# A change to a kernel

A Trainium2 kernel in raw Bass. Each change is traced through the code before it is run; then its result is given, and at the end why.

## The inputs

From the reference program:

~~~python
kernel_name = 'mk_adj_resnorm_d2_adj_r2_df4b3c'
_drawn_inputs = setup_inputs
def setup_inputs(seed: int=0):
    np.random.seed(seed)
    _w = jnp.asarray
    def _rec_inputs():
        import jax
        import jax.numpy as jnp
        _gk = jax.random.key(seed)
        x = -0.0002928 + 1 * jax.random.normal(jax.random.fold_in(_gk, 1), (4096, 256), jnp.float32)
        _a = jax.random.bernoulli(jax.random.fold_in(_gk, 2), 0.00195312, (4096, 4096))
        adj = _a.astype(jnp.int32)
        return (x, adj)
    x, adj = _rec_inputs()
    def _L0_gnn_setup():
        import jax, jax.numpy as jnp
        import numpy as np
        EPS = 1e-08
        key = jax.random.key(seed)
        k1, k2, k3 = jax.random.split(key, 3)
        N, IN_DIM, OUT_DIM = (4096, 256, 256)
        h = jax.random.normal(k1, (N, IN_DIM), dtype=jnp.float32)
        adj = jax.random.randint(k2, (N, N), 0, 2, dtype=jnp.int32)
        W = jax.random.normal(k3, (OUT_DIM, IN_DIM), dtype=jnp.float32) * (1.0 / np.sqrt(IN_DIM))
        return {'h': h, 'adj': adj, 'W': W}
    _L0_gnn_all = _L0_gnn_setup()
    _L0_gnn_in = {k: v for k, v in _L0_gnn_all.items() if k in ('W',)}
    del _L0_gnn_all
    def _L1_gnn_setup():
        import jax, jax.numpy as jnp
        import numpy as np
        N, D_IN, D_OUT = (4096, 256, 256)
        key = jax.random.key(seed)
        ks = jax.random.split(key, 8)
        scale_in = 1.0 / np.sqrt(D_IN)
        scale_cat = 1.0 / np.sqrt(2 * D_OUT)
        return {'x': jax.random.normal(ks[0], (N, D_IN), dtype=jnp.float32), 'adj': jax.random.randint(ks[1], (N, N), 0, 2, dtype=jnp.int32), 'W_self': jax.random.uniform(ks[2], (D_IN, D_OUT), jnp.float32, -scale_in, scale_in), 'b_self': jax.random.uniform(ks[3], (D_OUT,), jnp.float32, -scale_in, scale_in), 'W_nb': jax.random.uniform(ks[4], (D_IN, D_OUT), jnp.float32, -scale_in, scale_in), 'b_nb': jax.random.uniform(ks[5], (D_OUT,), jnp.float32, -scale_in, scale_in), 'W_comb': jax.random.uniform(ks[6], (2 * D_OUT, D_OUT), jnp.float32, -scale_cat, scale_cat), 'b_comb': jax.random.uniform(ks[7], (D_OUT,), jnp.float32, -scale_cat, scale_cat)}
    _L1_gnn_all = _L1_gnn_setup()
    _L1_gnn_in = {k: v for k, v in _L1_gnn_all.items() if k in ('W_self', 'b_self', 'W_nb', 'b_nb', 'W_comb', 'b_comb')}
    del _L1_gnn_all
    return {'x': x, 'adj': adj, 'L0_gnn_W': _L0_gnn_in['W'], 'L1_gnn_W_self': _L1_gnn_in['W_self'], 'L1_gnn_b_self': _L1_gnn_in['b_self'], 'L1_gnn_W_nb': _L1_gnn_in['W_nb'], 'L1_gnn_b_nb': _L1_gnn_in['b_nb'], 'L1_gnn_W_comb': _L1_gnn_in['W_comb'], 'L1_gnn_b_comb': _L1_gnn_in['b_comb']}
def setup_inputs(seed=0):
    import zlib
    import numpy as np
    out = dict(_drawn_inputs(seed))
    spreads = {}
    factors = {'L1_gnn_b_self': 6.224, 'L1_gnn_b_nb': 5.27, 'L1_gnn_b_comb': 3.169}
    for name, (base, spread) in spreads.items():
        noise = np.random.default_rng([zlib.crc32(name.encode()), seed]).standard_normal(out[name].shape)
        drawn = base * np.exp(spread * noise) if base else spread * noise
        out[name] = jnp.asarray(drawn.astype(out[name].dtype))
    for name, factor in factors.items():
        out[name] = (out[name] * factor).astype(out[name].dtype)
    return out
~~~

## The kernel

This version passes the check below. Parts that the changes do not touch are left out, as marked.

~~~python
import concourse.bass as bass
from concourse import mybir
from contextlib import ExitStack
import math
N, D, P = 4096, 256, 128
KD = D // P
NT = N // P
SUB = 4
SW = SUB * P
NS = N // SW
BITS = 8
# ... lines 12 to 18 stand in the diff
EPS_LN = 1e-5
SIM_SCALE = 1024.0
VAL_TOP = 8192.0
X1_SCALE = 2048.0
MASK_ONE = 2.0
EXP_BIAS = -1.0 + 13.0 * math.log(2.0)
def gnn_kernel(nc, x, adj, w0, w_self, b_self, w_nb, b_nb, w_comb, b_comb, out):
    f32, f16, bf16 = mybir.dt.float32, mybir.dt.float16, mybir.dt.bfloat16
    u16, u8, i32 = mybir.dt.uint16, mybir.dt.uint8, mybir.dt.int32
    ALU, ACT, AX = mybir.AluOpType, mybir.ActivationFunctionType, mybir.AxisListType
    ds = bass.ds
    ctx = ExitStack()
    with ctx:
        def sb(name, shape, dt):
            return ctx.enter_context(nc.sbuf_tensor(name, shape, dt))
        def sem(name):
            return ctx.enter_context(nc.semaphore(name))
        X = sb("X", [P, NT, D], f32)
        similar = sb("similar", [P, 2, KD, N], f16)
# ... lines 38 to 47 stand in the diff
        M1 = sb("M1", [P, KD, D], f32)
        M2 = sb("M2", [P, KD, D], f32)
        bias = sb("bias", [P, D], f32)
        ident32 = sb("ident32", [P, P], f32)
# ... lines 52 to 58 stand in the diff
        mixed = sb("mixed", [P, SUB, D], f32)
        minus_half = sb("minus_half", [P, SUB], f32)
# ... lines 61 to 67 stand in the diff
        mean_sum, mean_gap, gap2, squares, mean = (
            sb(n, [P, SUB], f32) for n in ("mean_sum", "mean_gap", "gap2", "squares", "mean"))
        rstd = sb("rstd", [P, SUB], f32)
        stage = sb("stage", [P, SUB, D], f32)
        Wh = words[:, :, :, :].rearrange("p s c w -> p (s c w)").bitcast(f32).rearrange(
            "p (t d) -> p t d", d=D)
        wst = Ph[:, :, :, :].rearrange("p q k w -> p (q k w)").bitcast(f32).rearrange(
# ... lines 75 to 77 left out
        wstT = Pl[:, :, :, :].rearrange("p q k w -> p (q k w)").bitcast(f32).rearrange(
# ... lines 79 to 83 left out
        xT = mask_flat[:, 0:4 * SW].bitcast(f32).rearrange("p (t k n) -> p t k n", t=SUB, k=KD)
        unit = mask_flat[:, 4 * SW:8 * SW].bitcast(f16).rearrange("p (h t d) -> p h t d", h=2, t=SUB)
        mask16 = mask_flat.bitcast(f16).rearrange("p (b w) -> p b w", w=SW)
        mask_pairs = mask_flat.bitcast(f16).rearrange("p (q w) -> p q w", w=2 * SW)
        x1s = values
        late = similar[:, :, :, :].rearrange("p h k n -> p (h k n)").bitcast(f32)
        aggT = late[:, 0:1024].rearrange("p (k n) -> p k n", k=KD)
        x1T = late[:, 1024:2048].rearrange("p (t k n) -> p t k n", t=SUB, k=KD)
        feat = late[:, 2048:3072].rearrange("p (t d) -> p t d", d=D)
        result = late[:, 3072:4096].rearrange("p (t d) -> p t d", d=D)
        ps = ctx.enter_context(nc.psum_tensor("ps", [P, 8, 512], f32))
        ps_flat = ps[:, :, :].rearrange("p b w -> p (b w)")
# ... lines 96 to 101 stand in the diff
        w_t, w_tc = sem("w_transposed"), sem("w_copied")
        bc_done, fused, fused_copied = sem("bias_columns"), sem("weights_fused"), sem("fused_copied")
        xt_done, xt_copied = sem("x_transposed"), sem("x_copied")
        wh_done, wh_copied, sq_done = sem("wh_done"), sem("wh_copied"), sem("squares_done")
        n2_done, rn_done = sem("norm2_done"), sem("rnorm_done")
        unit_hi, unit_done = sem("unit_high"), sem("unit_done")
        ut_done, ut_copied = sem("unit_transposed"), sem("unit_copied")
        top_done, max_done, all_max, scale_done, vscale_done = (
# ... lines 110 to 122 stand in the diff
        deg_sum, deg_max, rdeg_done = sem("deg_sum"), sem("deg_max"), sem("rdeg_done")
        x1_hi, x1_split = sem("x1_high"), sem("x1_split")
        mask_ready, mask_used = sem("mask_ready"), sem("mask_used")
        agg_copied = sem("agg_copied")
        x1t_done, x1t_copied = sem("x1_transposed"), sem("x1t_copied")
        feat_done, feat_b, feat_sum, feat_res = (
            sem("features_done"), sem("features_biased"), sem("features_summed"), sem("features_residual"))
        stored = sem("stored")
        block = ctx.enter_context(nc.Block())
# ... lines 132 to 149 stand in the diff
                sp.wait_ge(ln_done, NS + s + 1)
                sp.dma_start(out[ds(s * SW, SW), :].rearrange("(t p) d -> p t d", p=P),
                             result).then_inc(stored, 16)
            sp.wait_ge(ln_done, NS)
            stage_x1(0)
            with sp.Fori(1, NS) as s:
                sp.wait_ge(x1t_done, s)
# ... lines 157 to 159 left out
            sp.wait_ge(stored, 16 * NS)
        @block.gpsimd
        def _(pool):
            for t in (ident32, ident16, identb, diag2):
# ... lines 164 to 166 left out
            nc.gpsimd.memset(exp_bias[:], EXP_BIAS).then_inc(pool_step, 1)
# ... lines 168 to 181 left out
            with pool.Fori(0, 2 * NS) as at:
                pool.wait_ge(var_done, at + 1)
# ... lines 184 to 186 left out
        def _(pe):
# ... lines 188 to 207 left out
            def transpose_x(g):
                since(pe, xt_copied, g)
                pe.wait_ge(staged, 16 * g + 16)
                for t in range(SUB):
                    for k in range(KD):
                        at = (t * KD + k) * P
# ... lines 214 to 224 left out
            def transpose_unit(g):
                pe.wait_ge(unit_done, g + 1)
                since(pe, ut_copied, g)
                dst = ps_flat[:, 3072:4096].bitcast(f16)
                for h in range(2):
                    for k in range(KD):
                        for t in range(SUB):
                            at = (h * KD + k) * SW + t * P
                            last = nc.tensor.transpose(dst[:, at:at + P], unit[:, h, t, k * P:(k + 1) * P],
                                                       ident16[:])
# ... lines 235 to 239 left out
            with pe.Fori(1, NS - 1) as g:
                transpose_x(g + 1)
                project(g)
                transpose_unit(g - 1)
# ... lines 244 to 274 stand in the diff
                                         start=False, stop=False, skip_group_check=True)
                        last = nc.tensor.matmul(out_ps[:, t, 0:D + 1], lo, row[:, 0:D + 1],
# ... lines 277 to 284 stand in the diff
                                                   row_words[:, t, c * P:(c + 1) * P], identb[:])
                last.then_inc(words_t, 1)
            def attention_tile(s, begin):
                transpose_words(s)
                if begin:
                    pe.wait_ge(ut_copied, NS)
                    pe.wait_ge(vl_done, NS)
                else:
                    attend(s - 1, NC - 1, UNITS - 2)
                pe.wait_ge(words_stored, s + 1)
                similarities(s, 0, 0)
                if not begin:
                    attend(s - 1, NC - 1, UNITS - 1)
                similarities(s, 0, 1)
                for q in range(2, UNITS):
                    similarities(s, 0, q)
                    attend(s, 0, q - 2)
                with pe.Fori(1, NC) as c:
# ... lines 303 to 313 stand in the diff
                for b in range(BITS):
                    pe.wait_ge(mask_ready, BITS * (NC * s + c) + b + 1)
                    for k in range(KD):
                        for h in range(2):
                            jb = NC * b + c
                            at = (LOW if h else 0) + k * P
                            last = nc.tensor.matmul(ps[:, k, :],
                                                    x1s[:, ds(jb, 1), at:at + P].rearrange("p o n -> p (o n)"),
                                                    mask16[:, b, :],
                                                    start=first and b == 0 and h == 0,
                                                    stop=end and b == BITS - 1 and h == 1, skip_group_check=True)
                    last.then_inc(mask_used, 1)
            def transpose_x1(s):
                since(pe, x1t_copied, s)
                pe.wait_ge(staged, 16 * (NS + s + 1))
                for t in range(SUB):
                    for k in range(KD):
                        at = 1024 + (t * KD + k) * P
# ... lines 332 to 347 left out
            def layer_tile(s, begin):
# ... lines 349 to 355 left out
                else:
                    pe.wait_ge(x1_split, NC)
# ... lines 358 to 366 left out
        def _(act):
            def rows(w):
                return w.rearrange("(k p) d -> p k d", p=P)
            for dst, w in ((w0_in, w0), (wself_in, w_self), (wnb_in, w_nb)):
                act.dma_start(dst, rows(w)).then_inc(w_in, 16)
# ... lines 372 to 378 left out
            nc.scalar.copy(wstT[:, 2:6, :], ps[:, 1:3, :].rearrange("p i (k d) -> p (i k) d", k=KD)).then_inc(w_tc, 1)
            act.wait_ge(fused, 1)
            nc.scalar.copy(M1[:, :, :], ps[:, 3, :].rearrange("p (k d) -> p k d", k=KD))
            nc.scalar.copy(M2[:, :, :], ps[:, 4, :].rearrange("p (k d) -> p k d", k=KD)).then_inc(fused_copied, 1)
            def keep_wh(g):
                act.wait_ge(wh_done, g + 1)
                wh = Wh[:, ds(g * SUB, SUB), :]
                nc.scalar.copy(wh, ps_flat[:, 1024:2048].rearrange("p (t d) -> p t d", d=D)).then_inc(wh_copied, 1)
                act.wait_ge(wh_copied, g + 1)
                for t in range(SUB):
                    last = nc.scalar.activation(sign_junk[:, t * D:(t + 1) * D],
                                                Wh[:, ds(g * SUB + t, 1), :].rearrange("p o d -> p (o d)"),
                                                ACT.Square, accum_out=norm2[:, ds(g * SUB + t, 1)])
                last.then_inc(sq_done, 1)
            def keep_unit(g):
                act.wait_ge(ut_done, g + 1)
# ... lines 395 to 408 stand in the diff
            act.wait_ge(x_first, 16)
            stage_x(0)
            act.wait_ge(x_rest, 16)
            stage_x(1)
            stage_x(2)
            keep_wh(0)
            with act.Fori(1, NS - SUB - 1) as g:
                stage_x(g + 2)
                keep_wh(g)
                keep_unit(g - 1)
            with act.Fori(NS - SUB - 1, NS - 2) as g:
# ... lines 420 to 431 stand in the diff
            act.wait_ge(vscale_done, 1)
# ... lines 433 to 464 stand in the diff
                nc.scalar.mul(aggT[:, 0, :], ps[:, 0, :], 1.0 / (MASK_ONE * X1_SCALE)).then_inc(agg_copied, 1)
                act.wait_ge(x1t_done, s + 1)
                nc.scalar.copy(x1T, ps_flat[:, 1024:2048].rearrange("p (t k n) -> p t k n", t=SUB, k=KD)).then_inc(
                    x1t_copied, 1)
        @block.vector
        def _(dve):
            dve.wait_ge(w_t, 1)
            nc.vector.tensor_copy(w0T, ps[:, 0, :].rearrange("p (k d) -> p k d", k=KD))
            dve.wait_ge(wc_in, 16 * 6)
            dve.wait_ge(consts, 1)
            for k in range(2 * KD):
                last = nc.vector.tensor_scalar(bcast[:, k, :], ident32[:], 0.0, bcol[:, k:k + 1], ALU.mult, ALU.add)
            last.then_inc(bc_done, 1)
            dve.wait_ge(fused, 1)
            nc.vector.tensor_tensor(out=bias[:], in0=ps[:, 5, 0:D], in1=bcomb_in, op=ALU.add).then_inc(
                fused_copied, 1)
            nc.vector.memset(values[:, :, D:D + 2], 1.0)
            def copy_xt(g):
                dve.wait_ge(xt_done, g + 1)
                since(dve, wh_done, g)
                nc.vector.tensor_copy(xT, ps_flat[:, 0:1024].rearrange("p (t k n) -> p t k n", t=SUB, k=KD)).then_inc(
                    xt_copied, 1)
            def guard_norms(g):
                dve.wait_ge(sq_done, g + 1)
                since(dve, unit_done, g)
                nc.vector.tensor_scalar(rnorm[:], norm2[:, ds(g * SUB, SUB)], EPS_SIM, 1.0 / SIM_SCALE ** 2,
                                        ALU.add, ALU.mult).then_inc(n2_done, 1)
            def split_units(g):
                dve.wait_ge(rn_done, g + 1)
                since(dve, ut_done, g)
                for t in range(SUB):
                    row = Wh[:, ds(g * SUB + t, 1), :].rearrange("p o d -> p (o d)")
                    last = nc.vector.tensor_scalar(unit[:, 0, t, :], row, rnorm[:, t:t + 1], None, ALU.mult)
                last.then_inc(unit_hi, 1)
                dve.wait_ge(unit_hi, g + 1)
                for t in range(SUB):
                    row = Wh[:, ds(g * SUB + t, 1), :].rearrange("p o d -> p (o d)")
# ... lines 502 to 550 stand in the diff
            nc.vector.tensor_reduce(out=big[:, 0:1], in_=norm2[:], op=ALU.max, axis=AX.X).then_inc(top_done, 1)
            dve.wait_ge(top_done, 1)
            nc.vector.tensor_scalar(big[:, 0:1], big[:, 0:1], EPS_SIM, None, ALU.add).then_inc(max_done, 1)
            dve.wait_ge(scale_done, 1)
            nc.vector.tensor_scalar(big[:, 2:3], big[:, 2:3], VAL_TOP, None, ALU.mult)
            nc.vector.tensor_scalar(big[:, 3:4], big[:, 3:4], 1.0 / VAL_TOP, None, ALU.mult).then_inc(vscale_done, 1)
            dve.wait_ge(vscale_done, 1)
            with dve.Fori(0, NS) as g:
                dve.wait_ge(vh_done, g + 1)
                nc.vector.scalar_tensor_tensor(values[:, ds(g * SUB, SUB), LOW:LOW + D], Wh[:, ds(g * SUB, SUB), :],
                                               big[:, 2:3], values[:, ds(g * SUB, SUB), 0:D],
# ... lines 562 to 587 stand in the diff
                since(dve, ln_done, s)
                nc.vector.reciprocal(rsum[:], out_ps[:, :, D]).then_inc(rs_done, 1)
                dve.wait_ge(rs_done, s + 1)
                nc.vector.tensor_scalar(rsum[:], rsum[:], big[:, 3:4], None, ALU.mult).then_inc(rs_scaled, 1)
                dve.wait_ge(rs_scaled, s + 1)
                for t in range(SUB):
                    row = X[:, ds(SUB * s + t, 1), :].rearrange("p o d -> p (o d)")
                    last = nc.vector.scalar_tensor_tensor(mixed[:, t, :], out_ps[:, t, 0:D], rsum[:, t:t + 1], row,
                                                          ALU.mult, ALU.add)
                last.then_inc(attn_read, 1)
            def moments_of(tiles, at):
                since(dve, ln_done, at)
# ... lines 600 to 602 left out
                dve.wait_ge(st_done, at + 1)
                even, odd = stats[:, :, 0:3], stats[:, :, 3:6]
                nc.vector.tensor_tensor(out=mean_sum[:], in0=even[:, :, 1], in1=odd[:, :, 1], op=ALU.add)
                nc.vector.tensor_tensor(out=mean_gap[:], in0=even[:, :, 1], in1=odd[:, :, 1], op=ALU.subtract)
                nc.vector.tensor_tensor(out=squares[:], in0=even[:, :, 2], in1=odd[:, :, 2],
                                        op=ALU.add).then_inc(parts_done, 1)
                dve.wait_ge(parts_done, 2 * at + 1)
                nc.vector.tensor_scalar(mean[:], mean_sum[:], 0.5, None, ALU.mult)
                nc.vector.tensor_tensor(out=gap2[:], in0=mean_gap[:], in1=mean_gap[:], op=ALU.mult)
                nc.vector.tensor_scalar(squares[:], squares[:], 1.0 / D, EPS_LN, ALU.mult, ALU.add).then_inc(
                    parts_done, 1)
                dve.wait_ge(parts_done, 2 * at + 2)
                nc.vector.scalar_tensor_tensor(rstd[:], gap2[:], 0.25, squares[:], ALU.mult, ALU.add).then_inc(
                    var_done, 1)
            def normalise(dst, tiles, at):
                dve.wait_ge(rstd_done, at + 1)
                for t in range(SUB):
                    last = nc.vector.tensor_scalar(dst(t), tiles(t), mean[:, t:t + 1], rstd[:, t:t + 1],
                                                   ALU.subtract, ALU.mult)
                last.then_inc(ln_done, 1)
            def x_tile(s):
# ... lines 624 to 659 stand in the diff
                    if not begin:
# ... lines 661 to 670 stand in the diff
            nc.vector.reciprocal(rdeg[:], rdeg[:]).then_inc(rdeg_done, 1)
            dve.wait_ge(masked, UPS * NS)
            unpack_late(0, 0, True)
# ... lines 674 to 678 left out
            Xc = X[:, :, :].rearrange("p (b c) d -> p c b d", c=NC)
            x1c = x1s[:, :, :].rearrange("p (b c) d -> p c b d", c=NC)
            for c in range(NC):
                nc.vector.tensor_scalar(x1c[:, c, :, 0:D], Xc[:, c, :, :], X1_SCALE, None, ALU.mult).then_inc(x1_hi, 1)
                dve.wait_ge(x1_hi, c + 1)
                nc.vector.scalar_tensor_tensor(x1c[:, c, :, LOW:LOW + D], Xc[:, c, :, :], X1_SCALE,
                                               x1c[:, c, :, 0:D], ALU.mult, ALU.subtract).then_inc(x1_split, 1)
            def keep_aggregate(s):
                dve.wait_ge(mask_used, BITS * NC * (s + 1))
                since(dve, feat_done, s)
                nc.vector.tensor_scalar(aggT[:, 1, :], ps[:, 1, :], 1.0 / (MASK_ONE * X1_SCALE), None,
                                        ALU.mult).then_inc(agg_copied, 1)
            def finish_features(s):
                dve.wait_ge(feat_done, s + 1)
                since(dve, ln_done, NS + s)
                nc.vector.tensor_tensor(out=feat, in0=ps[:, 4:8, 0:D],
                                        in1=bias[:].rearrange("p (o d) -> p o d", o=1).broadcast_to([P, SUB, D]),
                                        op=ALU.add).then_inc(feat_b, 1)
# ... lines 697 to 703 left out
                nc.vector.scalar_tensor_tensor(feat, feat, 0.0, X[:, ds(SUB * s, SUB), :],
                                               ALU.max, ALU.add).then_inc(feat_res, 1)
# ... lines 706 to 738 left out
~~~

## The check

Each version is built for the chip and then run in the instruction-level simulator with its race detector on. The run must end, and the outputs must be finite and agree with the reference within bounds. A version can fail by a data race, a semaphore race, a deadlock, NaN or inf, wrong values, a read of memory that it has not written, or a refusal by the build. The simulator fills memory that was never written with NaN and refuses most reads of bytes that still belong to an earlier tile. The race detector takes semaphore waits and drains, with what follows from them, as order. Queue order serves between TensorE's matmuls and transposes, except in the row-tile case below; on another engine it does not order a compute instruction's write after an earlier compute instruction's read, whatever the distance. It also counts as data races, when nothing orders them, two engines on one PSUM bank and 32-partition quadrant, reads included; two matmuls from different row tiles of one tiling mode into one bank and quadrant; and two Pool instructions in which different Q7 cores both read or both write the same 16 partitions, the cores being counted from each operand's start partition. A wait on an engine's compute instruction covers its earlier compute instructions. Most reads of SBUF or PSUM bytes last written under another tensor's name are refused, padding included.

## Change 1, to the kernel above

~~~diff
--- before.py
+++ after.py
@@ -12,7 +12,7 @@
 NC = NT // BITS
 UNITS = BITS // 2
 UPS = NC * UNITS
-HALF = N // 2
+QUARTER = N // 4
 VW = 2 * D + 2
 LOW = D + 2
 EPS_SIM = 1e-8
@@ -38,10 +38,11 @@
         values = sb("values", [P, NT, VW], f16)
         words = sb("words", [P, NS, NC, SW], u16)
         mask = sb("mask", [P, BITS, SW], u16)
-        adj_in = sb("adj_in", [P, 2, HALF], i32)
-        bits = sb("bits", [P, 2, HALF], bf16)
-        pair = sb("pair", [P, 2, 2, SW], bf16)
-        quad = sb("quad", [P, 2, SW], bf16)
+        adj_in = sb("adj_in", [P, 2, QUARTER], i32)
+        bits = sb("bits", [P, 2, QUARTER], bf16)
+        pair = sb("pair", [P, 2, SW], bf16)
+        exps_split = sb("exps_split", [P, 2, 2, SUB, 2, P], f16)
+        mirror_in = sb("mirror_in", [P, 2, 2, SUB, 2, P], f16)
         row_words = sb("row_words", [P, SUB, SW], bf16)
         Ph = sb("Ph", [P, UNITS, 2, SW], f16)
         Pl = sb("Pl", [P, UNITS, 2, SW], f16)
@@ -52,7 +53,7 @@
         ident16 = sb("ident16", [P, P], f16)
         identb = sb("identb", [P, P], bf16)
         diag2 = sb("diag2", [P, P], f16)
-        sign_junk = sb("sign_junk", [P, HALF], u8)
+        sign_junk = sb("sign_junk", [P, QUARTER], u8)
         bcol = sb("bcol", [P, 2 * KD], f32)
         norm2 = sb("norm2", [P, NT], f32)
         rnorm = sb("rnorm", [P, SUB], f32)
@@ -61,7 +62,7 @@
         plus_half = sb("plus_half", [P, 1], f32)
         big = sb("big", [P, 4], f32)
         exp_bias = sb("exp_bias", [P, 1], f32)
-        degree = sb("degree", [P, NT, 2], f32)
+        degree = sb("degree", [P, NT, 4], f32)
         rdeg = sb("rdeg", [P, NT], f32)
         rsum = sb("rsum", [P, SUB], f32)
         stats = sb("stats", [P, SUB, 6], f32)
@@ -96,6 +97,7 @@
         sim_ps = [ps_flat[:, 0:1024], ps_flat[:, 1024:2048]]
         word_ps = sim_ps[0].bitcast(bf16)
         out_ps = ps[:, 4:8, :]
+        kept = nc.dram_tensor("kept_exps", (NS, NC, NS, P, SUB, 2, P), f16, kind="Internal").ap()
         x_first, x_rest, w_in, wc_in = sem("x_first"), sem("x_rest"), sem("w_in"), sem("wc_in")
         consts, staged, ln_done = sem("consts"), sem("staged"), sem("layernorm_done")
         pool_step = sem("pool_step")
@@ -110,13 +112,14 @@
             sem("row_max_done"), sem("max_done"), sem("all_max"), sem("scale_done"), sem("vscale_done"))
         vh_done, vl_done = sem("values_high"), sem("values_low")
         adj_ready = [sem("adj_ready0"), sem("adj_ready1")]
-        bits_done = [sem("bits_done0"), sem("bits_done1")]
-        deg_done = [sem("deg_done0"), sem("deg_done1")]
-        pairs_done, quads_done, row_words_done = sem("pairs_done"), sem("quads_done"), sem("row_words_done")
+        bits_done, deg_done = sem("bits_done"), sem("deg_done")
+        pairs_done, sums_done = sem("pairs_done"), sem("sums_done")
+        kept_done = {b: sem(f"kept_done{b}") for b in range(1, NS)}
+        mirror_ready = {b: sem(f"mirror_ready{b}") for b in range(NS - 1)}
         words_t, words_stored = sem("words_transposed"), sem("words_stored")
         unpacked, diag_done = sem("unpacked"), sem("diag_done")
-        sims, exps, masked, highs, lows, attended = (
-            sem("sims"), sem("exps"), sem("masked"), sem("highs"), sem("lows"), sem("attended"))
+        sims, exps, highs, lows, masked, attended = (
+            sem("sims"), sem("exps"), sem("highs"), sem("lows"), sem("masked"), sem("attended"))
         rs_done, rs_scaled, attn_read = sem("rsum_done"), sem("rsum_scaled"), sem("attn_read")
         st_done, parts_done, var_done, rstd_done = (
             sem("stats_done"), sem("moment_parts"), sem("variance_done"), sem("rstd_done"))
@@ -132,18 +135,69 @@
         def since(eng, s, v):
             if not (isinstance(v, int) and v <= 0):
                 eng.wait_ge(s, v)
+        def pair_of(k):
+            return UNITS - 1 - k % UNITS
+        def computed(s, k):
+            return [kk for kk in range(2) if 2 * pair_of(k) + kk >= s]
+        def mirrored(s, k):
+            return [kk for kk in range(2) if 2 * pair_of(k) + kk < s]
+        def units_computed(s):
+            return sum(1 for k in range(UNITS) if computed(s, k))
+        def computed_before(s, c, k):
+            return NC * sum(units_computed(i) for i in range(s)) + units_computed(s) * c + k
+        def unit_at(s, c, k):
+            return UPS * s + UNITS * c + k
+        def quarter(tile, r):
+            return 4 * tile + r + 1
         @block.sync
         def _(sp):
             xv = x.rearrange("(t p) d -> p t d", p=P)
             sp.dma_start(X[:, 0:SUB, :], xv[:, 0:SUB, :]).then_inc(x_first, 16)
             sp.dma_start(X[:, SUB:NT, :], xv[:, SUB:NT, :]).then_inc(x_rest, 16)
-            for h in range(2):
-                sp.dma_start(adj_in[:, h, :], adj[0:P, h * HALF:(h + 1) * HALF]).then_inc(adj_ready[h], 16)
-            with sp.Fori(1, NT) as t:
-                for h in range(2):
-                    sp.wait_ge(bits_done[h], t)
-                    sp.dma_start(adj_in[:, h, :], adj[ds(t * P, P), h * HALF:(h + 1) * HALF]).then_inc(
-                        adj_ready[h], 16)
+            def load_adj(tile, r):
+                sp.dma_start(adj_in[:, r % 2, :],
+                             adj[ds(tile * P, P), r * QUARTER:(r + 1) * QUARTER]).then_inc(adj_ready[r % 2], 16)
+            def next_adj(tile, r):
+                sp.wait_ge(bits_done, quarter(tile, r))
+                load_adj(tile if r < 2 else tile + 1, (r + 2) % 4)
+            load_adj(0, 0)
+            load_adj(0, 1)
+            with sp.Fori(0, SUB) as t:
+                for r in range(4):
+                    next_adj(t, r)
+            def load_mirror(s, c, k):
+                for kk in mirrored(s, k):
+                    b = 2 * pair_of(k) + kk
+                    since(sp, sims, unit_at(s, c, k) - 1)
+                    if isinstance(c, int) and c == 0:
+                        sp.wait_ge(kept_done[s], 16 * NC * s)
+                    sp.dma_start(mirror_in[:, k % 2, kk, :, :, :],
+                                 kept[b, ds(c, 1), s, :, :, :, :].rearrange("o p t h n -> (o p) t h n")).then_inc(
+                                     mirror_ready[b], 16)
+            def keep_exps(s, c, k):
+                for kk in computed(s, k):
+                    b = 2 * pair_of(k) + kk
+                    if b > s:
+                        sp.wait_ge(lows, computed_before(s, c, k) + 1)
+                        sp.dma_start(kept[s, :, b, :, ds(c, 1), :, :].rearrange("t p o h n -> p t (o h n)"),
+                                     exps_split[:, k % 2, kk, :, :, :].rearrange("p t h n -> p t (h n)")).then_inc(
+                                         kept_done[b], 16)
+            def traffic(s, c):
+                end = isinstance(c, int) and c == NC - 1
+                for k in range(UNITS):
+                    if k + 2 < UNITS:
+                        load_mirror(s, c, k + 2)
+                    elif not end:
+                        load_mirror(s, c + 1, k - 2)
+                    elif s + 1 < NS:
+                        load_mirror(s + 1, 0, k - 2)
+                    if s + 1 < NS and not (s + 2 == NS and end and k >= 2):
+                        next_adj(SUB * (s + 1) + c, k)
+                    keep_exps(s, c, k)
+            for s in range(NS):
+                with sp.Fori(0, NC - 1) as c:
+                    traffic(s, c)
+                traffic(s, NC - 1)
             def stage_x1(s):
                 sp.dma_start(stage[:, :, :], X[:, ds(s * SUB, SUB), :]).then_inc(staged, 16)
             def store(s):
@@ -244,31 +298,39 @@
             project(NS - 1)
             transpose_unit(NS - 2)
             transpose_unit(NS - 1)
-            def similarities(s, c, q):
-                n = UPS * s + UNITS * c + q
-                since(pe, lows, n - 1)
-                for kk in range(2):
-                    jb = NC * (2 * q + kk) + c
-                    terms = [(hj, hi, k) for hj, hi in ((0, 0), (0, 1), (1, 0)) for k in range(KD)]
-                    for i, (hj, hi, k) in enumerate(terms):
-                        last = nc.tensor.matmul(sim_ps[q % 2][:, kk * SW:(kk + 1) * SW],
-                                                similar[:, hj, k, ds(jb * P, P)],
-                                                similar[:, hi, k, ds(s * SW, SW)],
+            def similarities(s, c, k):
+                n = unit_at(s, c, k)
+                since(pe, masked, n - 1)
+                for kk in mirrored(s, k):
+                    b = 2 * pair_of(k) + kk
+                    pe.wait_ge(mirror_ready[b], 16 * (NC * (s - b - 1) + c + 1))
+                    dst = sim_ps[k % 2][:, kk * SW:(kk + 1) * SW].bitcast(f16)
+                    for h in range(2):
+                        for t in range(SUB):
+                            at = h * SW + t * P
+                            last = nc.tensor.transpose(dst[:, at:at + P], mirror_in[:, k % 2, kk, t, h, :], ident16[:])
+                for kk in computed(s, k):
+                    jb = NC * (2 * pair_of(k) + kk) + c
+                    terms = [(hj, hi, d) for hj, hi in ((0, 0), (0, 1), (1, 0)) for d in range(KD)]
+                    for i, (hj, hi, d) in enumerate(terms):
+                        last = nc.tensor.matmul(sim_ps[k % 2][:, kk * SW:(kk + 1) * SW],
+                                                similar[:, hj, d, ds(jb * P, P)],
+                                                similar[:, hi, d, s * SW:(s + 1) * SW],
                                                 start=(i == 0), stop=(i == len(terms) - 1))
                 last.then_inc(sims, 1)
-            def attend(s, c, q):
-                n = UPS * s + UNITS * c + q
-                first = isinstance(c, int) and c == 0 and q == 0
-                end = isinstance(c, int) and c == NC - 1 and q == UNITS - 1
-                pe.wait_ge(lows, n + 1)
+            def attend(s, c, k):
+                n = unit_at(s, c, k)
+                first = isinstance(c, int) and c == 0 and k == 0
+                end = isinstance(c, int) and c == NC - 1 and k == UNITS - 1
+                pe.wait_ge(masked, n + 1)
                 if first:
                     since(pe, attn_read, s)
                 for kk in range(2):
-                    jb = NC * (2 * q + kk) + c
+                    jb = NC * (2 * pair_of(k) + kk) + c
                     row = values[:, ds(jb, 1), :].rearrange("p o w -> p (o w)")
                     for t in range(SUB):
-                        hi = Ph[:, q, kk, t * P:(t + 1) * P]
-                        lo = Pl[:, q, kk, t * P:(t + 1) * P]
+                        hi = Ph[:, k, kk, t * P:(t + 1) * P]
+                        lo = Pl[:, k, kk, t * P:(t + 1) * P]
                         nc.tensor.matmul(out_ps[:, t, 0:D + 1], hi, row[:, 0:D + 1],
                                          start=first and kk == 0, stop=False, skip_group_check=True)
                         nc.tensor.matmul(out_ps[:, t, 0:D], hi, row[:, LOW:LOW + D],
@@ -277,8 +339,8 @@
                                                 start=False, stop=end and kk == 1, skip_group_check=True)
                 last.then_inc(attended, 1)
             def transpose_words(s):
-                pe.wait_ge(row_words_done, SUB * s + SUB)
-                since(pe, lows, UPS * s - 1)
+                pe.wait_ge(sums_done, 3 * SUB * (s + 1))
+                since(pe, masked, UPS * s - 1)
                 for t in range(SUB):
                     for c in range(NC):
                         last = nc.tensor.transpose(word_ps[:, c * SW + t * P:c * SW + (t + 1) * P],
@@ -303,11 +365,10 @@
                     for q in range(UNITS):
                         similarities(s, c, q)
                         attend(s, c - 1 if q < 2 else c, (q - 2) % UNITS)
-            attention_tile(0, True)
-            with pe.Fori(1, NS) as s:
-                attention_tile(s, False)
-            for q in (UNITS - 2, UNITS - 1):
-                attend(NS - 1, NC - 1, q)
+            for s in range(NS):
+                attention_tile(s, s == 0)
+            for k in (UNITS - 2, UNITS - 1):
+                attend(NS - 1, NC - 1, k)
             def aggregate(s, c):
                 first = isinstance(c, int) and c == 0
                 end = isinstance(c, int) and c == NC - 1
@@ -395,14 +456,13 @@
                 nc.scalar.copy(similar[:, :, :, ds(g * SW, SW)].rearrange("p h k n -> p (h k) n"),
                                ps_flat[:, 3072:4096].bitcast(f16).rearrange("p (a n) -> p a n", a=2 * KD)).then_inc(
                                    ut_copied, 1)
-            def count_degree(tile, h, squared=None):
-                act.wait_ge(bits_done[h], tile + 1)
+            def count_degree(tile, r, squared=None):
+                act.wait_ge(bits_done, quarter(tile, r))
                 act.wait_ge(sq_done, NS if squared is None else squared)
-                since(act, deg_done[0], tile + (1 if h else 0))
-                since(act, deg_done[1], tile)
-                nc.scalar.activation(sign_junk[:], bits[:, h, :], ACT.Sign,
-                                     accum_out=degree[:, ds(tile, 1), h:h + 1].rearrange("p o h -> p (o h)")
-                                     ).then_inc(deg_done[h], 1)
+                since(act, deg_done, quarter(tile, r) - 1)
+                nc.scalar.activation(sign_junk[:], bits[:, r % 2, :], ACT.Sign,
+                                     accum_out=degree[:, ds(tile, 1), r:r + 1].rearrange("p o h -> p (o h)")
+                                     ).then_inc(deg_done, 1)
             def stage_x(g):
                 since(act, xt_done, g)
                 act.dma_start(stage[:, :, :], X[:, ds(g * SUB, SUB), :]).then_inc(staged, 16)
@@ -420,12 +480,12 @@
                 stage_x(g + 2)
                 keep_wh(g)
                 keep_unit(g - 1)
-                for h in range(2):
-                    count_degree(g - (NS - SUB - 1), h, g + 1)
+                for r in range(4):
+                    count_degree(g - (NS - SUB - 1), r, g + 1)
             keep_wh(NS - 2)
             keep_unit(NS - 3)
-            for h in range(2):
-                count_degree(SUB - 1, h, NS - 1)
+            for r in range(4):
+                count_degree(SUB - 1, r, NS - 1)
             keep_wh(NS - 1)
             keep_unit(NS - 2)
             keep_unit(NS - 1)
@@ -433,32 +493,39 @@
             with act.Fori(0, NS) as g:
                 nc.scalar.activation(values[:, ds(g * SUB, SUB), 0:D], Wh[:, ds(g * SUB, SUB), :], ACT.Copy,
                                      scale=big[:, 2:3]).then_inc(vh_done, 1)
-            def unit_exps(s, c, q):
-                n = UPS * s + UNITS * c + q
-                act.wait_ge(sims, n + 1)
-                nc.scalar.activation(sim_ps[q % 2], sim_ps[q % 2], ACT.Exp, bias=exp_bias[:],
-                                     scale=1.0 / SIM_SCALE ** 2).then_inc(exps, 1)
-                act.wait_ge(masked, n + 1)
-                since(act, attended, n - (UNITS - 1))
-                nc.scalar.copy(Ph[:, q, :, :].rearrange("p k w -> p (k w)"), sim_ps[q % 2]).then_inc(highs, 1)
-            def iteration(s, c, pack):
-                for q in range(UNITS):
-                    unit_exps(s, c, q)
-                    if pack and q % 2:
-                        count_degree(SUB * (s + 1) + c, q // 2)
-            def exps_tile(s, pack):
+            def unit_exps(s, c, k):
+                kks = computed(s, k)
+                if not kks:
+                    return
+                f = computed_before(s, c, k)
+                z = sim_ps[k % 2][:, kks[0] * SW:2 * SW]
+                act.wait_ge(sims, unit_at(s, c, k) + 1)
+                nc.scalar.activation(z, z, ACT.Exp, bias=exp_bias[:], scale=1.0 / SIM_SCALE ** 2).then_inc(exps, 1)
+                act.wait_ge(exps, f + 1)
+                since(act, masked, unit_at(s, c, k) - 1)
+                for sp_, cp in (((s, c),) if k >= 2 else ((s, c - 1),)):
+                    if isinstance(cp, int) and cp < 0:
+                        sp_, cp = s - 1, NC - 1
+                    if sp_ >= 0:
+                        for kk in computed(sp_, k + 2):
+                            b = 2 * pair_of(k + 2) + kk
+                            if b > sp_:
+                                act.wait_ge(kept_done[b], 16 * (NC * sp_ + cp + 1))
+                nc.scalar.copy(exps_split[:, k % 2, kks[0]:2, :, 0, :].rearrange("p k t n -> p (k t) n"),
+                               z.rearrange("p (t n) -> p t n", n=P)).then_inc(highs, 1)
+            def iteration(s, c):
+                for k in range(UNITS):
+                    unit_exps(s, c, k)
+                    if s + 1 < NS:
+                        count_degree(SUB * (s + 1) + c, k)
+            for s in range(NS):
                 act.wait_ge(words_t, s + 1)
-                if isinstance(s, int) and s == 0:
+                if s == 0:
                     act.wait_ge(vl_done, NS)
-                nc.scalar.copy(words[:, ds(s, 1), :, :].rearrange("p o c w -> p (o c w)"), word_ps).then_inc(
-                    words_stored, 1)
-                iteration(s, 0, pack)
+                nc.scalar.copy(words[:, s, :, :].rearrange("p c w -> p (c w)"), word_ps).then_inc(words_stored, 1)
+                iteration(s, 0)
                 with act.Fori(1, NC) as c:
-                    iteration(s, c, pack)
-            exps_tile(0, True)
-            with act.Fori(1, NS - 1) as s:
-                exps_tile(s, True)
-            exps_tile(NS - 1, False)
+                    iteration(s, c)
             with act.Fori(0, NS) as s:
                 act.wait_ge(mask_used, BITS * NC * (s + 1))
                 since(act, feat_done, s)
@@ -502,49 +569,48 @@
                     last = nc.vector.scalar_tensor_tensor(unit[:, 1, t, :], row, rnorm[:, t:t + 1],
                                                           unit[:, 0, t, :], ALU.mult, ALU.subtract)
                 last.then_inc(unit_done, 1)
-            def take_bits(tile, h):
-                dve.wait_ge(adj_ready[h], 16 * tile + 16)
-                since(dve, deg_done[h], tile)
-                since(dve, pairs_done, 2 * tile)
-                for r in range(BITS // 2):
-                    last = nc.vector.tensor_scalar(bits[:, h, r * SW:(r + 1) * SW], adj_in[:, h, r * SW:(r + 1) * SW],
-                                                   0, float(2 ** (BITS // 2 * h + r)), ALU.is_gt, ALU.mult)
-                last.then_inc(bits_done[h], 1)
-            def sum_bits(tile, h):
-                dve.wait_ge(bits_done[h], tile + 1)
-                since(dve, quads_done, 2 * tile)
-                nc.vector.tensor_tensor(out=pair[:, h, :, :].rearrange("p a w -> p (a w)"),
-                                        in0=bits[:, h, 0:HALF // 2], in1=bits[:, h, HALF // 2:HALF],
-                                        op=ALU.add).then_inc(pairs_done, 1)
-                dve.wait_ge(pairs_done, 2 * tile + h + 1)
-                since(dve, row_words_done, tile)
-                nc.vector.tensor_tensor(out=quad[:, h, :], in0=pair[:, h, 0, :], in1=pair[:, h, 1, :],
-                                        op=ALU.add).then_inc(quads_done, 1)
-            def join_halves(s, t):
+            def pack(tile, r):
+                m = quarter(tile, r)
+                dve.wait_ge(adj_ready[r % 2], 16 * (2 * tile + r // 2) + 16)
+                since(dve, deg_done, m - 2)
+                since(dve, pairs_done, m - 2)
+                for i in range(2):
+                    last = nc.vector.tensor_scalar(bits[:, r % 2, i * SW:(i + 1) * SW],
+                                                   adj_in[:, r % 2, i * SW:(i + 1) * SW],
+                                                   0, float(2 ** (2 * r + i)), ALU.is_gt, ALU.mult)
+                last.then_inc(bits_done, 1)
+                dve.wait_ge(bits_done, m)
+                since(dve, sums_done, 3 * tile + r - 1)
+                nc.vector.tensor_tensor(out=pair[:, r % 2, :], in0=bits[:, r % 2, 0:SW],
+                                        in1=bits[:, r % 2, SW:2 * SW], op=ALU.add).then_inc(pairs_done, 1)
+                dve.wait_ge(pairs_done, m)
+            def add_pair(s, t, r):
                 tile = SUB * s + t
-                dve.wait_ge(quads_done, 2 * tile + 2)
-                since(dve, words_t, s)
-                nc.vector.tensor_tensor(out=row_words[:, ds(t, 1), :].rearrange("p o w -> p (o w)"),
-                                        in0=quad[:, 0, :], in1=quad[:, 1, :], op=ALU.add).then_inc(row_words_done, 1)
-            def pack(s, t, step):
-                if step % 2 == 0:
-                    take_bits(SUB * s + t, step // 2)
-                else:
-                    sum_bits(SUB * s + t, step // 2)
-                    if step == 3:
-                        join_halves(s, t)
+                if r == 0:
+                    return
+                if r == 1:
+                    since(dve, words_t, s)
+                row = row_words[:, ds(t, 1), :].rearrange("p o w -> p (o w)")
+                if r > 1:
+                    dve.wait_ge(sums_done, 3 * tile + r - 1)
+                nc.vector.tensor_tensor(out=row, in0=pair[:, 0, :] if r == 1 else row, in1=pair[:, r % 2, :],
+                                        op=ALU.add).then_inc(sums_done, 1)
             copy_xt(0)
             with dve.Fori(0, NS - SUB - 1) as g:
                 copy_xt(g + 1)
                 guard_norms(g)
                 split_units(g)
-            with dve.Fori(NS - SUB - 1, NS - 1) as g:
+            def group_and_words(g):
                 copy_xt(g + 1)
-                for step in range(4):
-                    pack(0, g - (NS - SUB - 1), step)
-                    if step == 1:
+                for r in range(4):
+                    pack(g - (NS - SUB - 1), r)
+                    add_pair(0, g - (NS - SUB - 1), r)
+                    if r == 1:
                         guard_norms(g)
                 split_units(g)
+            group_and_words(NS - SUB - 1)
+            with dve.Fori(NS - SUB, NS - 1) as g:
+                group_and_words(g)
             guard_norms(NS - 1)
             split_units(NS - 1)
             dve.wait_ge(sq_done, NS)
@@ -562,26 +628,45 @@
                                                ALU.mult, ALU.subtract).then_inc(vl_done, 1)
             def unpack(s, c):
                 since(dve, masked, UPS * s + UNITS * c)
-                w = words[:, ds(s, 1), ds(c, 1), :].rearrange("p o a w -> p (o a w)")
+                w = words[:, s, ds(c, 1), :].rearrange("p a w -> p (a w)")
                 for b in range(BITS):
                     last = nc.vector.tensor_scalar(mask[:, b, :], w, 14 - b, 0x4000,
                                                    ALU.logical_shift_left, ALU.bitwise_and)
                 last.then_inc(unpacked, 1)
                 dve.wait_ge(unpacked, NC * s + c + 1)
-                own = mask16[:, ds(s, 1), ds(c * P, P)].rearrange("p o n -> p (o n)")
+                own = mask16[:, s, ds(c * P, P)]
                 nc.vector.tensor_tensor(out=own, in0=own, in1=diag2[:], op=ALU.max).then_inc(diag_done, 1)
                 dve.wait_ge(diag_done, NC * s + c + 1)
-            def unit_mask(s, c, q):
-                n = UPS * s + UNITS * c + q
-                dve.wait_ge(exps, n + 1)
-                nc.vector.tensor_tensor(out=sim_ps[q % 2], in0=sim_ps[q % 2], in1=mask_pairs[:, q, :],
-                                        op=ALU.mult).then_inc(masked, 1)
-            def unit_low(s, c, q):
-                n = UPS * s + UNITS * c + q
-                dve.wait_ge(highs, n + 1)
-                nc.vector.tensor_tensor(out=Pl[:, q, :, :].rearrange("p k w -> p (k w)"), in0=sim_ps[q % 2],
-                                        in1=Ph[:, q, :, :].rearrange("p k w -> p (k w)"),
+            def unit_low(s, c, k):
+                kks = computed(s, k)
+                if not kks:
+                    return
+                dve.wait_ge(highs, computed_before(s, c, k) + 1)
+                split = exps_split[:, k % 2, kks[0]:2, :, :, :].rearrange("p k t h n -> p (k t) h n")
+                z = sim_ps[k % 2][:, kks[0] * SW:2 * SW].rearrange("p (t n) -> p t n", n=P)
+                nc.vector.tensor_tensor(out=split[:, :, 1, :], in0=z, in1=split[:, :, 0, :],
                                         op=ALU.subtract).then_inc(lows, 1)
+            def unit_mask(s, c, k):
+                n = unit_at(s, c, k)
+                since(dve, attended, n - (UNITS - 1))
+                if mirrored(s, k):
+                    dve.wait_ge(sims, n + 1)
+                for kk in mirrored(s, k):
+                    exps_t = sim_ps[k % 2][:, kk * SW:(kk + 1) * SW].bitcast(f16)
+                    for h, dst in enumerate((Ph, Pl)):
+                        last = nc.vector.tensor_tensor(out=dst[:, k, kk, :], in0=exps_t[:, h * SW:(h + 1) * SW],
+                                                       in1=mask16[:, 2 * pair_of(k) + kk, :], op=ALU.mult)
+                kks = computed(s, k)
+                if kks:
+                    dve.wait_ge(lows, computed_before(s, c, k) + 1)
+                    b = 2 * pair_of(k)
+                    m = mask16[:, b + kks[0]:b + 2, :].rearrange("p k (t n) -> p (k t) n", n=P)
+                    split = exps_split[:, k % 2, kks[0]:2, :, :, :].rearrange("p k t h n -> p (k t) h n")
+                    for h, dst in enumerate((Ph, Pl)):
+                        last = nc.vector.tensor_tensor(
+                            out=dst[:, k, kks[0]:2, :].rearrange("p k (t n) -> p (k t) n", n=P),
+                            in0=split[:, :, h, :], in1=m, op=ALU.mult)
+                last.then_inc(masked, 1)
             def read_attention(s):
                 dve.wait_ge(attended, UPS * (s + 1))
                 since(dve, attn_read, s)
@@ -624,36 +709,27 @@
                 return lambda t: X[:, ds(SUB * s + t, 1), :].rearrange("p o d -> p (o d)")
             def mixed_tile(t):
                 return mixed[:, t, :]
-            def first_iteration(s, finish, packs):
-                unpack_at(s, 0)
-                for q in range(UNITS):
-                    unit_mask(s, 0, q)
-                    if packs:
-                        pack(s + 1, 0, q)
-                    unit_low(s, 0, q)
-                    if finish and q == 0:
+            def iteration(s, c, finish):
+                unpack(s, c)
+                for k in range(UNITS):
+                    unit_low(s, c, k)
+                    if s + 1 < NS:
+                        pack(SUB * (s + 1) + c, k)
+                    unit_mask(s, c, k)
+                    if s + 1 < NS:
+                        add_pair(s + 1, c, k)
+                    if finish and k == 0:
                         read_attention(s - 1)
-                    if finish and q == 1:
+                    if finish and k == 1:
                         dve.wait_ge(attn_read, s)
                         moments_of(mixed_tile, s - 1)
-                    if finish and q == 3:
+                    if finish and k == 3:
                         normalise(x_tile(s - 1), mixed_tile, s - 1)
-            def unpack_at(s, c):
+            for s in range(NS):
                 dve.wait_ge(words_stored, s + 1)
-                unpack(s, c)
-            def softmax_tile(s, finish, packs):
-                first_iteration(s, finish, packs)
+                iteration(s, 0, s > 0)
                 with dve.Fori(1, NC) as c:
-                    unpack(s, c)
-                    for q in range(UNITS):
-                        unit_mask(s, c, q)
-                        if packs:
-                            pack(s + 1, c, q)
-                        unit_low(s, c, q)
-            softmax_tile(0, False, True)
-            with dve.Fori(1, NS - 1) as s:
-                softmax_tile(s, True, True)
-            softmax_tile(NS - 1, True, False)
+                    iteration(s, c, False)
             def unpack_late(s, c, begin):
                 w = words[:, ds(s, 1), ds(c, 1), :].rearrange("p o a w -> p (o a w)")
                 for b in range(BITS):
@@ -661,10 +737,8 @@
                         dve.wait_ge(mask_used, BITS * (NC * s + c - 1) + b + 1)
                     nc.vector.tensor_scalar(mask[:, b, :], w, 14 - b, 0x4000,
                                             ALU.logical_shift_left, ALU.bitwise_and).then_inc(mask_ready, 1)
-            dve.wait_ge(deg_done[0], NT)
-            dve.wait_ge(deg_done[1], NT)
-            nc.vector.tensor_tensor(out=rdeg[:], in0=degree[:, :, 0], in1=degree[:, :, 1], op=ALU.add).then_inc(
-                deg_sum, 1)
+            dve.wait_ge(deg_done, 4 * NT)
+            nc.vector.tensor_reduce(out=rdeg[:], in_=degree[:], op=ALU.add, axis=AX.X).then_inc(deg_sum, 1)
             dve.wait_ge(deg_sum, 1)
             nc.vector.tensor_scalar(rdeg[:], rdeg[:], 1.0, None, ALU.max).then_inc(deg_max, 1)
             dve.wait_ge(deg_max, 1)
~~~

### Trace

1. The diff, in order.
 - Constants: HALF=2048 becomes QUARTER=1024.
 - SBUF: adj_in, bits, pair and sign_junk shrink, quad goes, exps_split and mirror_in arrive, and degree gets 4 columns.
 - DRAM: Internal tensor `kept`.
 - Semaphores: bits_done, deg_done, pairs_done and sums_done are single; kept_done[1..7] and mirror_ready[0..6] are new.
 - Helpers: pair_of, computed, mirrored, computed_before, unit_at, quarter.
 - SP: quarter loads of adj, load_mirror, keep_exps, traffic.
 - PE: similarities transposes mirrored halves into sim_ps (banks 0-3); attend waits on `masked`; the tile loop is unrolled.
 - Act: count_degree by quarter; unit_exps writes exps_split.
 - DVE: pack, add_pair, unit_low before unit_mask; a reduce over degree.

2. Space per partition. Released: adj_in 8192, bits 4096, pair 2048, quad 2048, sign_junk 1024, in all 17408 bytes. Added: exps_split 2·2·4·2·128·2 = 8192, mirror_in 8192, degree 256, in all 16640. The total falls by 768 bytes.

3. Indices of the mirror. The store `kept[s, :, b, :, ds(c, 1), :, :]` puts at [s][t][b][p][c][h][n] the value for key p of block 4b+c and query n of subtile t in tile s. The load takes `kept[b, ds(c, 1), s, ...]`: partition is the item of tile s, t its subtile, n the item of block 4b+c. A transpose gives partition = item of block 4b+c and free = h·512+t·128+item of tile s. That is the layout the computed half has, so the values are right if the bytes have landed.

4. Unit counts. pair_of(k) = 3,2,1,0. units_computed(s) = 4,4,3,3,2,2,1,1 for s=0..7, and the computed units are always the lowest k. So computed_before(1,0,0) = 16, and DVE's `lows` and Act's `highs` match it. For s=7, c=3, k=0 it is 4·19+3 = 79, the last of 80. These counts close.

5. Adjacency pipeline. The load of quarter m (1-based) waits bits_done ≥ m-2 through next_adj, and pack waits `adj_ready[r % 2]` at 16·(2·tile+r//2)+16. For tile 5, r=3 this is 192, the twelfth load of slot 1. The bits slot is released by `since(dve, deg_done, m - 2)` and `since(dve, pairs_done, m - 2)`. The pair slot: r=2 waits sums_done ≥ 3·tile+1, the add that read pair 0 and pair 1. r=3 waits 3·tile+2; next tile's r=0 waits 3·tile+2, the add of r=2; r=1 waits 3·tile+3. All close.

6. PSUM. Unit n writes sim_ps[k%2] after `masked` ≥ n-1, so unit n-2 has been fully read. In a mixed unit (s=1, k=3) kk=0 is transposed into one bank and kk=1 is computed in the next; Act's z starts at kks[0]·512 and stays off the mirrored bank. DVE reads the mirrored bank after sims n+1 and PE returns only after masked. The f16 PSUM reads are element aligned and each two-input op has at most one PSUM input. This closes.

7. mirror_in reuse. Unit n's load waits sims ≥ n-1, so unit n-2 and those before it, the previous user of the slot among them, have been through PE. `mirror_ready[b]` wanted at 16·(4(s-b-1)+c+1) is the count of loads up to that one, and the next load of the same b is four units later. This closes.

8. Does the mirror load wait for the store it reads? The guard is
 `if isinstance(c, int) and c == 0: sp.wait_ge(kept_done[s], 16 * NC * s)`.
 The callers are `with sp.Fori(0, NC - 1) as c: traffic(s, c)`, then `traffic(s, NC - 1)`. Inside the loop c is a loop variable, as the same isinstance test elsewhere presumes. `load_mirror(s, c, k + 2)` therefore emits no kept_done wait, even on the trip c=0. Only `load_mirror(s + 1, 0, k - 2)` passes integer 0, and it covers k=0 and k=1. mirrored(s,1) is empty until s=5, mirrored(s,0) until s=7. For s=1..4 the SP wait on kept_done[s] is never emitted.

9. Tile 1 by hand. The first mirror load is (s=1, c=0, k=3), b=0, at k=1 of traffic(1,0). It reads kept[0,0,1,:,all 4 subtiles]. Subtile 3 is written by keep_exps(0,3,3), the DMA that brings kept_done[1] to 64. The load waits `sims` ≥ 19-1 = 18 (units 0..17). PE unit 17 needs masked ≥ 16, that is unit 15, which needs its lows, but not the store's completion. SP also passed lows ≥ 17 for keep(1,0,0), which needs Act's unit (1,0,0). That unit waits on kept_done for computed(0,2), b=2 and b=3, not b=1.

10. Does another engine's wait cover it? Act waits kept_done[1] ≥ 64 in unit (1,0,1), since k+2=3 gives b=1. Sims 18 comes before that work, and lows 17 belongs to unit (1,0,0). Neither leads back to it. Both DMAs are on the SP queue, but the Trainium skill's DMA page states that a DMA reading what an earlier one wrote is not ordered by queue or engine, and that the completion semaphore must be waited for by the issuer. The read of `kept` in DRAM is unordered with the write of subtile 3.

11. exps_split reuse. Act's wait covers `computed(sp_, k + 2)`, which assumes the other unit of the slot was computed. At s=2, unit 3 is not computed (b=0,1). Slot 1 is then used by unit 1 only, at every c. At (2,1,1) `computed(2, 3)` is empty, so no kept_done wait precedes the copy into exps_split[:,1], while keep(2,0,1), storing b=4 and b=5, may still be reading it. `masked` orders DVE's reads only. This is a second unordered pair, a write after a DMA read, later in the run. Tiles 4 and 5 repeat it in both slots.

12. Deadlock check. load_mirror(7,0,0) at traffic(6,3), k=2 waits kept_done[7] ≥ 448; keep(6,3,0), the 28th, was issued at k=0. load_mirror(5,0,1) waits kept_done[5] ≥ 320 at k=3 of (4,3); keep(4,3,1) was issued at k=1. Neither blocks for ever.

13. Weighing. Space, legality, index mapping and counts hold. The missing kept_done wait for tiles 1 to 4 is structural and is met first, at tile 1; the exps_split reuse follows at tile 2. Stale data could also follow on some timings, but the unordered DRAM write and read is there on every schedule. The forecast is a data race on `kept`.

Verdict before the run: it fails with a data race (chance of passing: 5 in 100).

### Result

The version failed with a data race.

~~~text
RaceCondition: Single-core race (core 0)
READ(kept_exps) without proper synchronization with prior op WRITE(kept_exps) that updates kept_done1 to 64, but this READ only waited on kept_done1 >= 48. Both are SDMA packets (numbered per (queue, engine) ring, over the whole run, in the order their producers registered them): prior is packets on HWDGE queue of SP (qSPDynamicHW) engines 0,1,2,3,4,5,6,7,8,9,10,11,12,13,14,15 (#63 on engine 0); current is packets on HWDGE queue of SP (qSPDynamicHW) engines 0,1,2,3,4,5,6,7,8,9,10,11,12,13,14,15 (#67 on engine 0): same ring (engine 0), but no packet from #63 up to (not including) #67 carries DM [cut]
Prior Instruction I-231 :  SP DMACopy wait:S[lows]>=16 out=[dt.float16@kept_exps_set+131840:[[1024, 128], [1048576, 4], [1, 256]]] in=[dt.float16@exps_split_set+3072:[[4096, 128], [256, 4], [1, 256]]] queue=qSPDynamicHW mode=Copy oob_is_err=True cce_op=AluOpType.bypass single_packet=False ant_dge_precooked=True  update:S[kept_done1]+=16
Current Instruction I-280 :  SP DMACopy out=[dt.float16@mirror_in_set+2048:[[4096, 128], [1, 1024]], R64[SP_bcreg0_lo:SP_bcreg0_hi]] in=[dt.float16@kept_exps_set:R[SP_tmp_278][[1024, 128], [1, 1024]], R64[SP_bcreg0_lo:SP_bcreg0_hi]] queue=qSPDynamicHW mode=Copy oob_is_err=True cce_op=AluOpType.bypass single_packet=False ant_dge_precooked=True  update:S[mirror_ready0]+=16
~~~

## Trying a fix

Steps 8 and 9 found it: I-280 loads with only `kept_done1` >= 48 known, while I-231's store brings the count to 64. Every mirror load needs the full `kept_done[s]` wait. Step 11's missed `exps_split` store is mended too, by choosing the last computed unit of the slot.

~~~diff
--- before.py
+++ after.py
@@ -170,6 +170,5 @@
                     b = 2 * pair_of(k) + kk
                     since(sp, sims, unit_at(s, c, k) - 1)
-                    if isinstance(c, int) and c == 0:
-                        sp.wait_ge(kept_done[s], 16 * NC * s)
+                    sp.wait_ge(kept_done[s], 16 * NC * s)
                     sp.dma_start(mirror_in[:, k % 2, kk, :, :, :],
                                  kept[b, ds(c, 1), s, :, :, :, :].rearrange("o p t h n -> (o p) t h n")).then_inc(
@@ -508,6 +507,7 @@
                         sp_, cp = s - 1, NC - 1
                     if sp_ >= 0:
-                        for kk in computed(sp_, k + 2):
-                            b = 2 * pair_of(k + 2) + kk
+                        prev = k + 2 if computed(sp_, k + 2) else k
+                        for kk in computed(sp_, prev):
+                            b = 2 * pair_of(prev) + kk
                             if b > sp_:
                                 act.wait_ge(kept_done[b], 16 * (NC * sp_ + cp + 1))
~~~

Tile s receives exactly 4·s stores on `kept_done[s]`, so 16·NC·s is its final count and each store is issued before the first load that waits. Act now waits for the slot's previous stores at every reuse, before the next store on that semaphore can be issued. No space or count changes. A fault elsewhere that the early stop hid is the main risk; the recounted waits make a pass likely. Chance of passing: 82 in 100.

The patched version passed the check.

The pass confirms the `kept` race is gone; the patched version was not run on a chip. The first hunk cures it. "Every mirror load needs the full `kept_done[s]` wait" is too wide: the first load of tiles 1, 3 and 4 needs it, and tiles 5 to 7 had it. "Step 11's missed `exps_split` store" was already ordered by later SP DMAs; the second hunk, not tested by itself, adds unneeded order.

## Why change 1 failed

The deciding rule is on the Trainium skill's DMA page: a later DMA may read stale bytes that an earlier one writes, even on one engine and queue, and the issuing engine must wait for the completion semaphore. Before the change there was no `kept` tensor and no DRAM round trip: each half was computed in PSUM. A chip could therefore read stale `kept` data (not run).

The trace in hindsight. The forecast of the race was right, and steps 8 to 10 decided it.

Step 11 is false. "no kept_done wait precedes the copy": Act's unit (2,1,0) waits `kept_done[3]` >= 144, a store issued behind keep(2,0,1) on SP. In tile 4, later adjacency loads on SP reach Act through `adj_ready`, `bits_done` and `count_degree`. Within one ring a later packet's write comes after an earlier packet's read, and these 128-partition DMAs use the same 16 rings; the reuse needs no more. "Tiles 4 and 5 repeat it in both slots" also fails: tile 5's slot 1 holds only b=5 and is never stored. Step 13 repeats the claim of a second fault.

The patched version mends that claimed fault as well, so its pass does not show that the second hunk was needed.

To carry over. When a DRAM scratch round trip guards its load by a test for an integer loop index, list which calls really pass that integer and still load something, and look for the wait on the store's completion, on the issuing engine itself or in a chain of waits that reaches it before the load. Before calling reuse of a store's source unordered, follow waits on later DMAs of the same queue and engines, which cover earlier reads.
